# A change to a kernel

A Trainium2 kernel in raw Bass. Each change is traced through the code before it is run; then its result is given, and at the end why.

## The inputs

The reference program's inputs, by name, type and shape:

~~~text
x: float32 [4, 1024, 512]
ctx_1024: float32 [4, 64, 512]
mask_Bx1xSxS2_bf1: bool [4, 1, 1024, 64]
L0_attn_W_in: float32 [1024, 512]
L0_attn_b_in: float32 [1024]
L0_attn_A: float32 [16, 16]
L0_attn_Bm: float32 [16, 512]
L0_attn_Cm: float32 [512, 16]
L0_attn_W_gate: float32 [512, 512]
L0_attn_b_gate: float32 [512]
L0_attn_W_out: float32 [512, 512]
L0_attn_b_out: float32 [512]
L0_xattn_Wq: float32 [512, 512]
L0_xattn_bq: float32 [512]
L0_xattn_Wk: float32 [512, 512]
L0_xattn_bk: float32 [512]
L0_xattn_Wv: float32 [512, 512]
L0_xattn_bv: float32 [512]
L0_xattn_Wo: float32 [512, 512]
L0_xattn_bo: float32 [512]
L0_ffn_weight: float32 [512, 512]
L0_ffn_aux_weight1: float32 [512, 512]
L0_ffn_aux_weight2: float32 [512, 512]
L0_ffn_bias: float32 [512]
L1_attn_Wg: float32 [512, 512]
L1_attn_bg: float32 [512]
L1_attn_Wv: float32 [512, 512]
L1_attn_bv: float32 [512]
L1_attn_Wo: float32 [512, 512]
L1_attn_bo: float32 [512]
L1_xattn_Wq: float32 [512, 512]
L1_xattn_bq: float32 [512]
L1_xattn_Wk: float32 [512, 512]
L1_xattn_bk: float32 [512]
L1_xattn_Wv: float32 [512, 512]
L1_xattn_bv: float32 [512]
L1_xattn_Wo: float32 [512, 512]
L1_xattn_bo: float32 [512]
L1_ffn_w_gate: float32 [1408, 512]
L1_ffn_w_up: float32 [1408, 512]
L1_ffn_w_down: float32 [512, 1408]
~~~

## The kernel

This version passes the check below. Parts that the changes do not touch are left out, as marked.

~~~python
from contextlib import ExitStack
import concourse.bass as bass
from concourse import mybir
F32 = mybir.dt.float32
U32 = mybir.dt.uint32
U8 = mybir.dt.uint8
BF16 = mybir.dt.bfloat16
ALU = mybir.AluOpType
ACT = mybir.ActivationFunctionType
AX = mybir.AxisListType
P = 128
B = 4
T = 1024
D = 512
# ... lines 15 to 17 left out
H = 16
DH = D // H
HC = P // DH
# ... lines 21 to 34 left out
        self.sem = sem
    def at(self, n):
        return max(n, 0)
# ... lines 38 to 45 left out
class Kernel:
    def __init__(self, nc, ctx, a, out):
# ... lines 48 to 50 left out
        self.ones = self.sb(ctx, "ones", [P, P])
# ... lines 52 to 64 left out
        self.four = [ctx.enter_context(nc.psum_tensor(f"bank{i}", [P, 2048], F32)) for i in range(2)]
        self.bank = [self.four[i // 4][:, (i % 4) * 512:(i % 4 + 1) * 512] for i in range(8)]
    def sb(self, ctx, name, shape, dt=F32):
        return ctx.enter_context(self.nc.sbuf_tensor(name, shape, dt))
# ... lines 69 to 93 left out
        sb = lambda n, s: k.sb(ctx, "space_" + n, s)
# ... lines 95 to 127 left out
def prepare(k):
    s = k.tick("const")
    with k.nc.Block() as block:
# ... lines 131 to 137 left out
        def _(e):
            e.memset(k.ones[:, :], 1.0)
            e.memset(k.mhalf[:, :], -0.5)
PIECES = ((0, 512), (512, 512), (1024, FI - 1024))
SLOT = 2 * GT
RING = 16
# ... lines 144 to 146 left out
DOWN_AT = RING * SLOT
# ... lines 148 to 163 left out
def ssm_and_weight_products(k):
    a, bank, w = k.a, k.bank, k.spaces
    HM = H * KPH
    SC5 = float(DH) ** -0.5
    with ExitStack() as ctx:
        sb = lambda n, s, dt=F32: k.sb(ctx, "ssm_" + n, s, dt)
        sem = lambda n: k.tick("ssm_" + n)
# ... lines 171 to 184 left out
        s_zero, s_const, s_small, s_bm, s_wo = (sem(n) for n in ("zero", "one_row_made", "small", "w_Bm", "w_out"))
# ... lines 186 to 190 left out
        s_pm, s_pc, s_mm, s_mc = sem("power_mm"), sem("power"), sem("MT_mm"), sem("MT")
# ... lines 192 to 215 left out
        with k.nc.Block() as block:
            @block.sync
            def _(e):
# ... lines 219 to 229 left out
                e.wait_ge(s_zero.sem, s_zero.at(4))
                e.dma_start(BmP[:, :, 0:ST], chunked(a["L0_attn_Bm_T"])).then_inc(s_bm.sem, 16)
                for b in range(B):
                    q = slice(QB * b, QB * b + ST)
# ... lines 234 to 279 left out
            def _(e):
# ... lines 281 to 312 left out
                def outs(g, r):
                    e.wait_ge(s_mc.sem, s_mc.at(1 + 16 * B))
                    e.wait_ge(s_h.sem, s_h.at((SCAN + 1) * (g + 1)))
                    e.wait_ge(s_sum.sem, s_sum.at(B * g + 2 * r))
                    for b in (2 * r, 2 * r + 1):
                        q = slice(QB * b, QB * b + QB)
                        e.matmul(bank[OUT + b % 2][:, :], Hs[g % 2][q, :], MT[q, :], start=True, stop=True).then_inc(s_o.sem, 1)
                def weights_transposed(g, m, h):
                    if (g, m, h) in TRANSPOSE:
# ... lines 322 to 325 left out
                        if u == 0:
                            e.wait_ge(s_mc.sem, s_mc.at(1))
# ... lines 328 to 381 left out
                def values(b):
                    if b == 0:
                        e.wait_ge(s_lv.sem, s_lv.at(16))
                        e.wait_ge(s_rows.sem, s_rows.at(48))
                    out = turn(V_AT(b))
                    for c in range(C):
                        for r in range(2):
                            e.matmul(out[S2 * r:S2 * r + S2, :], w.cT[:, c, b * S2:(b + 1) * S2], w.WvT[:, c, :], start=(c == 0), stop=False)
                    for r in range(2):
                        mm = e.matmul(out[S2 * r:S2 * r + S2, :], k.ones[0:1, 0:S2], w.bv[0:1, :], start=False, stop=True)
                    mm.then_inc(s_c.sem, 1)
# ... lines 393 to 397 left out
                def strided_outputs(n):
# ... lines 399 to 403 left out
                    for r in range(2):
                        mm = e.matmul(out[HM * r:HM * r + HM, :], k.ones[0:1, 0:HM], w.bo5[0:1, :], start=False, stop=True)
# ... lines 406 to 441 left out
                for b in range(B):
                    values(b)
# ... lines 444 to 463 left out
                e.matmul(out, k.ones[0:1, :], w.lbo[0:1, :], start=False, stop=True).then_inc(s_c.sem, 1)
            @block.scalar
            def _(e):
                def gate_weights(h):
                    x = slice(h * D // 2, (h + 1) * D // 2)
# ... lines 469 to 486 left out
                for g in GROUPS:
# ... lines 488 to 498 left out
                    if g == 0:
                        e.wait_ge(s_mm.sem, s_mm.at(1))
                        e.activation(MT[:, :], bank[WTR][:, :], ACT.Copy).then_inc(s_mc.sem, 1)
                        e.wait_ge(s_mc.sem, s_mc.at(1))
                        for b in range(B):
                            r = QB * b + ST
                            e.dma_start(MT[r:r + 1, :], a["L0_attn_b_out"].rearrange("(a n) -> a n", a=1)).then_inc(s_mc.sem, 16)
# ... lines 506 to 510 left out
                def key_slots(j, m, out, bias):
                    x = done(j)
                    for h in range(HC):
                        q = slice(DH * h, DH * h + DH)
                        x_head = x[q, 0:B * S2].rearrange("p (b m h) -> p b m h", b=B, h=H)[:, :, :, HC * m + h]
                        i = e.activation(out[q, m, :, HC * m + h, :], x_head, ACT.Identity, bias=bias[q, m:m + 1])
                    i.then_inc(s_ce.sem, 1)
                def key_blocks(m):
                    x = done(K_AT(m))
                    for h in range(HC):
                        q = slice(DH * h, DH * h + DH)
# ... lines 522 to 524 left out
                def value_blocks(b):
                    x = done(V_AT(b))
                    for r in range(2):
                        q = slice(S2 * r, S2 * r + S2)
                        i = e.activation(w.VBD[q, b, :, r * DH:(r + 1) * DH], x[q, :].rearrange("p (n r d) -> p n r d", r=2, d=DH)[:, :, r, :],
# ... lines 530 to 555 left out
            def _(e):
                for n, t in enumerate((Pw[0], PwT[0])):
                    e.memset(t[:, :], 0.0).then_inc(s_zero.sem, 1)
                for n, t in enumerate((BmP, CmP)):
                    e.memset(t[:, :, :], 0.0).then_inc(s_zero.sem, 1)
# ... lines 561 to 590 left out
            def _(e):
# ... lines 592 to 682 left out
                for g in range(G + 3):
# ... lines 684 to 707 left out
                    if g == G + 1:
                        e.wait_ge(s_cols.sem, s_cols.at(16 * 5))
                        for c in range(C):
                            e.tensor_scalar(w.bqr[:, c, :], k.ones[:, :], bq5[:, c:c + 1], None, ALU.mult).then_inc(s_bqr.sem, 1)
                        e.wait_ge(s_wst[1].sem, s_wst[1].at(16 * IC))
                        for c in range(C):
                            e.tensor_scalar(w.lbvr[:, c, :], k.ones[:, :], lbv[:, c:c + 1], None, ALU.mult).then_inc(s_lr.sem, 1)
                        e.wait_ge(s_rows.sem, s_rows.at(48))
                        e.tensor_scalar(w.bo5[0:1, :], w.bo5[0:1, :], 1.0 / H, None, ALU.mult).then_inc(s_bs.sem, 1)
def cross_attention_and_linears(k):
    a, bank = k.a, k.bank
    W = H * S2
    NT = B * G
    SC = float(DH) ** -0.5
    with ExitStack() as ctx:
        sb = lambda n, s, dt=F32: k.sb(ctx, "xl_" + n, s, dt)
        sem = lambda n: k.tick("xl_" + n)
# ... lines 725 to 962 left out
                    e.wait_ge(s_a3.sem, s_a3.at(n))
                    e.tensor_tensor(TH[:, :], bank[turn(n + 3, 2)][:, :], lb[:, :], ALU.add).then_inc(s_lbd.sem, 1)
                def added(n):
                    y = x_tile(n)
                    e.wait_ge(s_th.sem, s_th.at(n + 1))
                    e.tensor_tensor(y, TH[:, :], y, ALU.add).then_inc(s_a3.sem, 1)
                    statistics(n, y, st3, mv3, ve3, s_a3, s_t3, s_m3, s_v3, s_r3)
                e.wait_ge(s_bq.sem, s_bq.at(16))
                e.tensor_scalar(bqs[:, :], bq[:, :], SC, None, ALU.mult).then_inc(s_bqs.sem, 1)
                e.wait_ge(s_lb.sem, s_lb.at(32))
                for s in SLOTS:
                    if there(s - 4):
                        biased(s - 4)
                    if there(s - 1):
                        total(s - 1)
                    if there(s - 4):
                        added(s - 4)
                    if there(s):
                        masked(s)
                    if there(s - 4):
                        normal(s - 4, mv3, rs3, s_r3, s_x3)
                    if there(s):
                        shifted(s)
                    if there(s - 2):
                        attended(s - 2)
                        normal(s - 2, mv2, rs2, s_r2, s_x2)
FULL = P + 1
def local_attention(k):
    a, bank = k.a, k.bank
    WIN = 2 * P
    NC, NS = B * C, B * C * G
    AHEAD, LAG, BEFORE = 12, 2, 10
    TILES = 4
    NT = B * G
    assert RING == AHEAD + LAG + 2 and NS % RING == 0 and WIN * HC == SLOT
    HG = G // 2
    with ExitStack() as ctx:
        sb = lambda n, s, dt=F32: k.sb(ctx, "la2_" + n, s, dt)
        sem = lambda n: k.tick("la2_" + n)
        TR = [k.tiles[:, n * SLOT:(n + 1) * SLOT].rearrange("p (h q) -> p h q", h=HC) for n in range(RING)]
        WgT, WvT, bg = k.local_weights
        piece = lambda n, w=1: k.tiles[:, DOWN_AT + n * D:DOWN_AT + (n + w) * D]
        XT = [piece(n).rearrange("p (c t) -> p c t", c=C) for n in range(2)]
        Gs, SG, GH, VS, GQ = ([piece(n + i) for i in range(m)] for n, m in ((2, 2), (4, 1), (5, 2), (7, 2), (9, 2)))
        s2, n2, rn = (sb(n, [P, H]) for n in ("s2", "n2", "rn"))
        nc, ln, yr = (sb(n, [P, G * H]) for n in ("nc", "ln", "yr"))
        y1, y2 = sb("y1", [P, G * H], BF16), sb("y2", [P, G * H], BF16)
        Y3 = sb("Y3", [P, G * H, 3])
        YT = [sb(f"YT{n}", [3 * H, D], BF16) for n in range(2)]
        s_t, s_xc, s_g, s_ga, s_v, s_vc = (sem(n) for n in ("xT_mm", "xT", "g_mm", "g", "v_mm", "v"))
        s_sg, s_s2, s_n2, s_nc, s_r, s_ln, s_gh = (sem(n) for n in (
            "square", "square_sum", "norm2", "norm2_bound", "inv_norm", "log", "unit"))
        s_ys, s_y, s_gt, s_gc, s_yt, s_yc = (sem(n) for n in ("y_step", "y", "unitT_mm", "unitT", "yT_mm", "yT"))
        d_gh, d_v, d_gq, d_y = ([sem(f"stored_{m}{n}") for n in range(2)] for m in ("unit", "v", "unitT", "y"))
        tile_x = lambda m: k.x_tile(m // G, m % G)
        by_tile = lambda ap, m: ap.rearrange("(b c) p t -> b p c t", b=B)[m // G][:, :, (m % G) * P:(m % G + 1) * P]
# ... lines 1019 to 1026 stand in the diff
        S0, CR, MC = sb("S0", [P, WIN]), sb("CR", [P, WIN]), sb("MC", [P, P])
# ... lines 1028 to 1035 stand in the diff
        d_ao = [Tick(d) for d in k.d_ao]
        VB, WoT = k.out_weights
        AE = sb("AE", [P, C, P])
        ste, mve, vee, rse = (sb(n, [P, w]) for n, w in (("ste", 6), ("mve", 2), ("vee", 1), ("rse", 1)))
        s_eb, d_ae, s_eo, s_ea, s_et, s_em, s_ev, s_er, s_ex = (sem(n) for n in (
            "early_biased", "early_load", "early_out", "early_sum", "early_stats", "early_mean", "early_var", "early_rstd", "early_x"))
        LO = 5
        product_at, sum_at, normal_at = ({NS - AHEAD + 2 * (i + 2 * n + 1): n for n in range(EARLY)} for i in range(3))
        s_arg, s_T, s_TM, s_gat = (sem(n) for n in ("arg_mm", "tanh", "tanh_masked", "gathered"))
        s_d, s_u, s_p, s_pm, s_pv, s_pair = (sem(n) for n in ("dot_mm", "u", "exp", "exp_masked", "pv_mm", "pair_mm"))
        s_s0, s_sq, s_ao, s_a0 = (sem(n) for n in ("first_sums", "normaliser", "out", "first_out"))
        s_gs, s_gp, s_z, s_S, s_den, s_u4, s_i0, s_inv = (sem(n) for n in (
            "tile_sums", "pair_sums", "z", "S_mm", "denominator", "fourth_power", "inverse_step", "inverse"))
        s_f0, s_f1, s_f2, s_f3, s_gse = (sem(n) for n in ("half_sum", "sum_inverse", "sum_inverse4", "fitness_share", "scaled"))
        DOT, ARG, WB, PVS = k.four[0], k.four[1][:, 0:1024], 6, 7
        four = lambda x: x.rearrange("p (h q) -> p h q", h=HC)
        cols = lambda t: P if t == G - 1 else WIN
        half_of = lambda h: slice(h * D, h * D + D)
        there = lambda n: 0 <= n < NS
        tile = lambda m: 0 <= m < NT
        s_next = sem("next_stage_weights")
        ROUNDS = range(-AHEAD - 4 * BEFORE - 4, NS + LAG + 2, 2)
        projected = lambda p: (p // 4 + BEFORE, p // 2 % 2)
        batch_next = lambda p: (p + 2) // (G * C) if (p + 2) % (G * C) == 0 and 0 <= p + 2 < NS else None
        batch_of = lambda m: m // G - 1 if m % G == 0 and 0 < m <= NT else None
        at_chunk = lambda p, d: (p - d) // G if (p - d) % G == 0 and 0 <= (p - d) // G < NC else None
        with k.nc.Block() as block:
            @block.sync
            def _(e):
                def load_tile(buffers, sems, src, x):
                    n, t = x // G, x % G
                    e.dma_start(buffers[x % TILES][:, :], src[n][:, t * P:(t + 1) * P]).then_inc(sems[x % TILES].sem, 16)
                def load_gt(n, h):
                    e.dma_start(GT[n % 2][:, h * D:(h + 1) * D], k.GTd[:, n, h * D:(h + 1) * D]).then_inc(d_gt[n % 2][h].sem, 16)
                def load_rows(n):
                    b, c = n // C, n % C
                    for p in range(2):
                        r, y = 2 * QB * (n % 2) + QB * p, 3 * (HC * c + 2 * p)
                        e.dma_start(LR[r:r + 6, :], k.YD[b][y:y + 6, :]).then_inc(d_row[n % 2].sem, 16)
                        for h in range(2):
                            e.dma_start(RR[r + 6:r + 9, h, :], k.YD[b][y + 3 * h:y + 3 * h + 3, :]).then_inc(d_row[n % 2].sem, 16)
                def projections_stored(m, part):
                    if part == 0:
                        if tile(m - 1):
                            n = m - 1
                            e.wait_ge(s_vc.sem, s_vc.at(n + 1))
                            e.dma_start(by_tile(k.VNd, n), VS[n % 2].rearrange("p (c d) -> p c d", c=C)).then_inc(d_v[n % 2].sem, 16)
                        if tile(m - 2):
                            n = m - 2
                            e.wait_ge(s_gc.sem, s_gc.at(n + 1))
                            e.dma_start(k.GTd[:, n // G * C:(n // G + 1) * C, n % G * P:(n % G + 1) * P],
                                        GQ[n % 2].rearrange("p (c t) -> p c t", c=C)).then_inc(d_gq[n % 2].sem, 16)
                        b = batch_of(m - 1)
                        if b is not None:
                            for h in range(2):
                                e.wait_ge(s_yc.sem, s_yc.at(2 * b + h + 1))
                                e.dma_start(k.YD[b][:, half_of(h)], YT[h][:, :]).then_inc(d_y[h].sem, 16)
                    elif tile(m - 1):
                        n = m - 1
                        e.wait_ge(s_gh.sem, s_gh.at(n + 1))
                        e.dma_start(by_tile(k.GNd, n), GH[n % 2].rearrange("p (c d) -> p c d", c=C)).then_inc(d_gh[n % 2].sem, 16)
                def batch_stored(b):
                    for s in (*d_v, *d_gh, *d_gq):
                        e.wait_ge(s.sem, s.at(16 * (G // 2) * (b + 1)))
                    for s in d_y:
                        e.wait_ge(s.sem, s.at(16 * (b + 1)))
                units = k.FW.rearrange("(n i) p d -> n p i d", n=3)
                down_rows = k.FW[2 * IC:3 * IC].rearrange("i p d -> (i p) d")
                def feed_forward_weights(s):
                    for n, last in enumerate(LAST_IN):
                        x = NS - RING + last
                        if s == (x + 3) // 2 * 2:
                            e.wait_ge(s_pv.sem, s_pv.at(x + 1))
                            c, w = PIECES[n]
                            for r, at in enumerate((GATE_AT[n], UP_AT[n])):
                                e.dma_start(k.tiles[:, at:at + C * w].rearrange("p (i d) -> p i d", d=D),
                                            units[r][:, c // P:(c + w) // P, :]).then_inc(k.d_w[n], 16)
                def weights_after_projections(i):
                    if i == 0:
                        for s in (s_v, s_gh, s_s2, s_gt):
                            e.wait_ge(s.sem, s.at(NT))
                    if i < 8:
                        j, q = i // 2, (0, 6, IC)[i % 2:i % 2 + 2]
                        at = DOWN_AT + q[0] * D
                        e.dma_start(k.tiles[32 * j:32 * j + 32, at:at + (q[1] - q[0]) * D].rearrange("p (i d) -> p i d", d=D),
                                    down_rows[32 * (IC * j + q[0]):32 * (IC * j + q[1]), :].rearrange("(i p) d -> p i d", p=32)).then_inc(k.d_wd, 16)
                    elif i == 8:
                        e.dma_start(VB, k.SW[:, VO_AT:FOLDED]).then_inc(s_next.sem, 16)
                    elif i < 11:
                        c = 2 * (i - 9)
                        e.dma_start(WoT[:, c:c + 2, :], chunked(a["L1_attn_Wo_T"])[:, c:c + 2, :]).then_inc(s_next.sem, 16)
                e.wait_ge(s_zero.sem, s_zero.at(2))
                for n in range(2):
                    for p in range(2):
                        r = 2 * QB * n + QB * p
                        e.dma_start(RR[r:r + 3, 0, :], LR[6:9, :]).then_inc(s_one.sem, 16)
                        e.dma_start(RR[r + 3:r + 6, 1, :], LR[6:9, :]).then_inc(s_one.sem, 16)
                for s in ROUNDS:
                    p = s + AHEAD
                    b = batch_next(p)
                    if b is not None:
                        batch_stored(b)
                        if b:
                            e.wait_ge(s_arg.sem, s_arg.at(G * (C * b - 1)))
                        load_rows(C * b)
                    projections_stored(*projected(p))
                    n = at_chunk(p, -G)
                    if n is not None and n % C:
                        e.wait_ge(s_arg.sem, s_arg.at(G * (n - 1)))
                        load_rows(n)
                    for x in (p + 1, p + 2):
                        if there(x):
                            e.wait_ge(s_gat.sem, s_gat.at(x - TILES + 2))
                            load_tile(GN, d_gn, k.GNd, x)
                    for h in range(2):
                        n = at_chunk(p, 4 * h - 2)
                        if n is not None:
                            e.wait_ge(s_d.sem, s_d.at(G * (n - 2) + 4 * h + 4))
                            load_gt(n, h)
                    x = s - LAG - 1
                    if there(x):
                        m = x // 2
                        e.wait_ge(s_ao.sem, s_ao.at(m + 1))
                        if m % HG == 0:
                            e.wait_ge(s_a0.sem, s_a0.at(m // HG + 1))
                        e.dma_start(k.AOd[:, m // HG, (m % HG) * WIN:(m % HG + 1) * WIN], AO[m % 4][:, :]).then_inc(d_ao[m % 4].sem, 16)
                    for x in (s + 1, s + 2):
                        if there(x):
                            y = x - TILES
                            if y % 2:
                                e.wait_ge(s_pv.sem, s_pv.at(y + 2))
                            else:
                                e.wait_ge(s_pair.sem, s_pair.at(y // 2 + 1))
                            load_tile(VN, d_vn, k.VNd, x)
                    if p >= C * G * (B - 1) + 2:
                        weights_after_projections((p - C * G * (B - 1) - 2) // 2)
                    if s + 4 in product_at:
                        n = product_at[s + 4]
                        e.wait_ge(d_ao[0].sem, d_ao[0].at(16 * C * (n + 1)))
                        e.wait_ge(s_eo.sem, s_eo.at(n))
                        e.dma_start(AE[:, :, :], k.AOd[:, n * C:(n + 1) * C, 0:P]).then_inc(d_ae.sem, 16)
                    feed_forward_weights(s)
                e.wait_ge(s_next.sem, s_next.at(48))
            @block.gpsimd
# ... lines 1180 to 1187 stand in the diff
                                pattern=[[1, P]], channel_multiplier=-1).then_inc(s_mc.sem, 1)
                by_head = BO[:, :].rearrange("p (h d) -> p h d", h=HC)
                e.memset(BO[:, :], 1.0).then_inc(s_bo.sem, 1)
                e.wait_ge(s_bo.sem, s_bo.at(1))
                e.affine_select(out=by_head, in_=by_head, compare_op=ALU.is_ge, fill=0.0, base=0,
                                pattern=[[-DH, HC], [0, DH]], channel_multiplier=1).then_inc(s_bo.sem, 1)
                e.wait_ge(s_bo.sem, s_bo.at(2))
                e.affine_select(out=by_head, in_=by_head, compare_op=ALU.is_ge, fill=0.0, base=DH - 1,
                                pattern=[[DH, HC], [0, DH]], channel_multiplier=-1).then_inc(s_bo.sem, 1)
                def own_tile(x, fill):
                    return e.affine_select(out=x[:, :, 0:P], in_=x[:, :, 0:P], compare_op=ALU.is_ge, fill=fill, base=0,
                                           pattern=[[0, HC], [1, P]], channel_multiplier=-1)
                def next_tile(x, fill):
                    return e.affine_select(out=x[:, :, P:WIN], in_=x[:, :, P:WIN], compare_op=ALU.is_ge, fill=fill, base=0,
                                           pattern=[[0, HC], [-1, P]], channel_multiplier=1)
                def mask_tanh(p):
                    e.wait_ge(s_T.sem, s_T.at(p + 1))
                    i = own_tile(TR[p % RING], -1.0)
                    if p % G < G - 1:
                        i = next_tile(TR[p % RING], -1.0)
                    i.then_inc(s_TM.sem, 1)
                def mask_exp(x):
                    e.wait_ge(s_p.sem, s_p.at(x + 1))
                    i = own_tile(TR[x % RING], 0.0)
                    if x % G < G - 1:
                        i = next_tile(TR[x % RING], 0.0)
                    i.then_inc(s_pm.sem, 1)
                def inverse_norm(m):
                    e.wait_ge(s_n2.sem, s_n2.at(m + 1))
                    e.wait_ge(s_gh.sem, s_gh.at(m))
                    e.tensor_tensor(rn[:, :], n2[:, :], k.mhalf[:, 0:H], ALU.pow).then_inc(s_r.sem, 1)
                for s in ROUNDS:
                    p = s + AHEAD
                    m, part = projected(p)
                    if there(p):
                        mask_tanh(p)
                    if there(s):
                        mask_exp(s)
                    if there(p):
                        mask_tanh(p + 1)
                    if there(s):
                        mask_exp(s + 1)
                    if part == 1 and tile(m):
                        inverse_norm(m)
                    if s in product_at:
                        x = k.x_tile(product_at[s], 0)
                        e.wait_ge(s_next.sem, s_next.at(48))
                        e.wait_ge(s_t.sem, s_t.at(NT))
                        e.tensor_tensor(x, x, VB[:, BO_AT - VO_AT:FOLDED - VO_AT], ALU.add).then_inc(s_eb.sem, 1)
                    if s in sum_at:
                        e.wait_ge(s_ev.sem, s_ev.at(sum_at[s] + 1))
                        e.wait_ge(s_ex.sem, s_ex.at(sum_at[s]))
                        e.tensor_tensor(rse[:, :], vee[:, :], k.mhalf[:, 0:1], ALU.pow).then_inc(s_er.sem, 1)
            @block.tensor
            def _(e):
                def arguments(p):
                    n, t = p // G, p % G
                    if t == 0:
                        e.wait_ge(d_row[n % 2].sem, d_row[n % 2].at(96 * (n // 2 + 1)))
                        if n == 0:
                            e.wait_ge(s_one.sem, s_one.at(16 * 8))
                    e.wait_ge(s_T.sem, s_T.at(p))
                    for r in range(2):
                        q = slice(2 * QB * (n % 2) + QB * r, 2 * QB * (n % 2) + QB * r + QB)
                        o = bank[4 + r][:, :].rearrange("p (h q) -> p h q", h=2)[:, :, 0:cols(t)]
# ... lines 1253 to 1281 stand in the diff
                    if t in (0, 2):
                        e.wait_ge(s_gse.sem, s_gse.at(2 * n + 1 + t // 2))
                    if t % 2 == 0:
                        e.wait_ge(s_u.sem, s_u.at(x))
                        m, part = projected(x + AHEAD)
                        e.wait_ge(s_xc.sem, s_xc.at(min(m + 1 + part, NT)))
                        e.wait_ge(s_ga.sem, s_ga.at(min(m + part, NT)))
                        e.wait_ge(s_vc.sem, s_vc.at(min(m, NT)))
                        e.wait_ge(s_gc.sem, s_gc.at(min(m - 1, NT)))
                        e.wait_ge(s_yc.sem, s_yc.at(2 * min((m - 1) // G, B)))
                    for h in range(HC):
                        q = slice(DH * h, DH * h + DH)
                        mm = e.matmul(bank[h][:, (t % 2) * WIN:(t % 2) * WIN + cols(t)],
# ... lines 1295 to 1306 stand in the diff
                                      start=False, stop=last)
                    return mm
                def attend(x):
# ... lines 1310 to 1326 stand in the diff
                    if n == 0 and r == 0:
                        e.wait_ge(s_bo.sem, s_bo.at(3))
                    e.matmul(bank[4][:, :], BO[:, :], ZZ[:, half_of(r)], start=True, stop=True).then_inc(s_S.sem, 1)
                def projections(m, part, s):
                    e.wait_ge(s_u.sem, s_u.at(min(s + 2, NS)))
                    if part == 0:
                        e.wait_ge(s_yc.sem, s_yc.at(2 * min((m - 1) // G, B)))
                        if tile(m):
                            e.wait_ge(s_xc.sem, s_xc.at(m + 1))
                            e.wait_ge(s_ga.sem, s_ga.at(m))
                            for c in range(C):
                                mm = e.matmul(bank[1][:, :], XT[m % 2][:, c, :], WgT[:, c, :], start=(c == 0), stop=(c == C - 1))
                            mm.then_inc(s_g.sem, 1)
                        if tile(m + 1):
                            n = m + 1
                            e.wait_ge(s_xc.sem, s_xc.at(n))
                            for c in range(C):
                                mm = e.transpose(bank[0][:, c * P:(c + 1) * P], tile_x(n)[:, c * P:(c + 1) * P], k.ident[:, :])
                            mm.then_inc(s_t.sem, 1)
                    else:
                        if tile(m):
                            e.wait_ge(s_vc.sem, s_vc.at(m))
                            for c in range(C):
                                mm = e.matmul(bank[2][:, :], XT[m % 2][:, c, :], WvT[:, c, :], start=(c == 0), stop=(c == C - 1))
                            mm.then_inc(s_v.sem, 1)
                        if tile(m - 1):
                            n = m - 1
                            e.wait_ge(s_gh.sem, s_gh.at(n + 1))
                            e.wait_ge(s_gc.sem, s_gc.at(n))
                            for c in range(C):
                                mm = e.transpose(bank[3][:, c * P:(c + 1) * P], GH[n % 2][:, c * P:(c + 1) * P], k.ident[:, :])
                            mm.then_inc(s_gt.sem, 1)
                        b = batch_of(m)
                        if b is not None:
                            e.wait_ge(s_y.sem, s_y.at(b + 1))
                            e.wait_ge(s_xc.sem, s_xc.at(min(m + 2, NT)))
                            e.wait_ge(s_ga.sem, s_ga.at(min(m + 1, NT)))
                            for h in range(2):
                                for q in range(HG):
                                    g = HG * h + q
                                    mm = e.transpose(bank[h][0:3 * H, q * P:(q + 1) * P],
                                                     Y3[:, g * H:(g + 1) * H, :].rearrange("p h s -> p (h s)"), k.ident[:, :])
                                mm.then_inc(s_yt.sem, 1)
                def local_out(n):
                    e.wait_ge(s_T.sem, s_T.at(NS))
                    e.wait_ge(s_next.sem, s_next.at(48))
                    e.wait_ge(d_ae.sem, d_ae.at(16 * (n + 1)))
                    e.wait_ge(s_ea.sem, s_ea.at(n))
                    for c in range(C):
                        mm = e.matmul(bank[LO][:, :], AE[:, c, :], WoT[:, c, :], start=(c == 0), stop=(c == C - 1))
                    mm.then_inc(s_eo.sem, 1)
                for s in ROUNDS:
                    p, x = s + AHEAD, s - LAG
                    chains = [(at_chunk(p, 6 + HG * h), h) for h in range(2)]
                    late = any(n is not None for n, _ in chains)
                    if there(s):
                        dots(s)
                        dots(s + 1)
                    if p == 0:
                        e.wait_ge(s_mc.sem, s_mc.at(2))
                        e.matmul(bank[PVS][:, 0:P], k.ones[:, :], MC[:, :], start=True, stop=True).then_inc(s_cm.sem, 1)
                    if there(p) and not late:
                        arguments(p)
                    for n, h in chains:
                        if n is not None:
                            sums(n, h, p)
                    if there(p - 2):
                        gather(p - 2)
                        gather(p - 1)
                    if there(p) and late:
                        for n, h in chains:
                            if n is not None:
                                e.wait_ge(s_den.sem, s_den.at(4 * n + 2 * h + 2))
                        arguments(p)
                    if there(x):
                        attend(x)
                    if there(p):
                        arguments(p + 1)
                    projections(*projected(p), s)
                    if s in product_at:
                        local_out(product_at[s])
                    if there(x):
                        attend(x + 1)
            @block.scalar
            def _(e):
                def tanh(p):
                    t = p % G
                    e.wait_ge(s_arg.sem, s_arg.at(p + 1))
                    e.wait_ge(s_pv.sem, s_pv.at(p - RING + 1))
                    e.activation(TR[p % RING][:, :, 0:cols(t)], four(ARG[:, :])[:, :, 0:cols(t)], ACT.Tanh).then_inc(s_T.sem, 1)
                def exp(x):
                    y = TR[x % RING][:, :, 0:cols(x % G)]
                    e.wait_ge(s_u.sem, s_u.at(x + 1))
                    e.activation(y, y, ACT.Exp).then_inc(s_p.sem, 1)
                def denominator(n, h):
                    e.wait_ge(s_S.sem, s_S.at(2 * n + h + 1))
                    e.wait_ge(s_i0.sem, s_i0.at(2 * n + h))
                    e.activation(UU[:, :], bank[4][:, :], ACT.Square, scale=0.25 / T).then_inc(s_den.sem, 1)
                    e.activation(ZZ[:, half_of(h)], bank[4][:, :], ACT.Identity, bias=k.ones[:, 0:1], scale=-0.25 / T).then_inc(s_den.sem, 1)
                def fourth_power(n, h):
                    e.wait_ge(s_den.sem, s_den.at(4 * n + 2 * h + 1))
                    e.wait_ge(s_d.sem, s_d.at(G * (n - 1)))
                    e.activation(GS[n % 2][:, half_of(h)], UU[:, :], ACT.Square).then_inc(s_u4.sem, 1)
                def normaliser(m):
                    e.wait_ge(s_pair.sem, s_pair.at(m + 1))
                    e.wait_ge(s_ao.sem, s_ao.at(m - 1))
                    if m % HG == 0:
                        e.wait_ge(s_s0.sem, s_s0.at(m // HG + 1))
                        src = S0[:, :]
                    else:
                        src = bank[PVS][:, WIN:2 * WIN]
                    e.activation(SQ[m % 2][:, :], src, ACT.Square, bias=half[:, :], scale=1.0 / FULL).then_inc(s_sq.sem, 1)
                def x_transposed(m):
                    e.wait_ge(s_t.sem, s_t.at(m + 1))
                    e.wait_ge(s_v.sem, s_v.at(m - 1))
                    e.activation(XT[m % 2][:, :, :], bank[0][:, :].rearrange("p (c t) -> p c t", c=C), ACT.Copy).then_inc(s_xc.sem, 1)
                def g_square(m):
                    e.wait_ge(s_ga.sem, s_ga.at(m + 1))
                    e.wait_ge(s_s2.sem, s_s2.at(m))
                    e.activation(SG[0], Gs[m % 2], ACT.Square).then_inc(s_sg.sem, 1)
                def unit_transposed(m):
                    e.wait_ge(s_gt.sem, s_gt.at(m + 1))
                    e.wait_ge(d_gq[m % 2].sem, d_gq[m % 2].at(16 * (m // 2)))
                    e.activation(GQ[m % 2], bank[3][:, :], ACT.Copy).then_inc(s_gc.sem, 1)
                def v_scaled(m):
                    e.wait_ge(s_v.sem, s_v.at(m + 1))
                    e.wait_ge(d_v[m % 2].sem, d_v[m % 2].at(16 * (m // 2)))
                    e.activation(VS[m % 2], bank[2][:, :], ACT.Copy, scale=1.0 / FULL).then_inc(s_vc.sem, 1)
                def logarithms(b):
                    e.wait_ge(s_nc.sem, s_nc.at(G * (b + 1)))
                    e.wait_ge(s_ys.sem, s_ys.at(6 * b))
                    e.activation(ln[:, :], nc[:, :], ACT.Ln, scale=1.0 / EPS_COS).then_inc(s_ln.sem, 1)
                def y_transposed(b):
                    for h in range(2):
                        e.wait_ge(s_yt.sem, s_yt.at(2 * b + h + 1))
                        e.wait_ge(d_y[h].sem, d_y[h].at(16 * b))
                        e.activation(YT[h][:, :], bank[h][0:3 * H, :], ACT.Copy).then_inc(s_yc.sem, 1)
                e.wait_ge(s_con.sem, s_con.at(1))
                for s in ROUNDS:
                    p, x = s + AHEAD, s - LAG
                    m, part = projected(p)
                    b = batch_of(m)
                    first = lambda x: there(x) and x // 2 % HG == 0
                    if first(x - 2):
                        normaliser((x - 2) // 2)
                    if part == 1 and tile(m):
                        g_square(m)
                    for h in range(2):
                        n = at_chunk(p, 6 + HG * h)
# ... lines 1476 to 1497 left out
                    if there(x) and not first(x):
                        normaliser(x // 2)
            @block.vector
            def _(e):
                def scores(x):
                    y = TR[x % RING][:, :, 0:cols(x % G)]
                    d = four(DOT[:, :])[:, :, (x % 2) * WIN:(x % 2) * WIN + cols(x % G)]
                    e.wait_ge(s_d.sem, s_d.at(x - x % 2 + 2))
                    e.scalar_tensor_tensor(out=y, in0=y, scalar=1.0, in1=d, op0=ALU.add, op1=ALU.mult).then_inc(s_u.sem, 1)
                def tile_sums(n, h):
                    tiles = slice(HG * h, HG * h + HG)
                    e.wait_ge(d_gt[n % 2][h].sem, d_gt[n % 2][h].at(16 * (n // 2 + 1)))
                    e.tensor_reduce(gsum[:, tiles], GT[n % 2][:, h * D:(h + 1) * D].rearrange("p (t q) -> p t q", t=HG), AX.X,
                                    ALU.add).then_inc(s_gs.sem, 1)
                    e.wait_ge(s_gs.sem, s_gs.at(2 * n + h + 1))
                    if h == 0:
                        e.tensor_copy(gpair[:, 0:1], gsum[:, 0:1]).then_inc(s_gp.sem, 1)
                        e.tensor_tensor(gpair[:, 1:HG], gsum[:, 0:HG - 1], gsum[:, 1:HG], ALU.add).then_inc(s_gp.sem, 1)
                    else:
                        e.tensor_tensor(gpair[:, HG:G], gsum[:, HG - 1:G - 1], gsum[:, HG:G], ALU.add).then_inc(s_gp.sem, 1)
                def z(n, h):
                    e.wait_ge(s_gp.sem, s_gp.at(3 * n + 2 + h))
                    e.wait_ge(s_gat.sem, s_gat.at(G * n + HG * h + HG))
                    e.wait_ge(s_gse.sem, s_gse.at(2 * n - 1 + h))
                    for t in range(HG * h, HG * h + HG):
                        i = e.scalar_tensor_tensor(out=ZZ[:, t * P:(t + 1) * P], in0=bank[WB][:, (t % HG) * P:(t % HG + 1) * P],
# ... lines 1524 to 1549 left out
                def out(m):
                    y = AO[m % 4]
                    if m % HG == 0:
                        e.wait_ge(s_pair.sem, s_pair.at(m + 1))
                        e.wait_ge(s_sq.sem, s_sq.at(m - HG + 1))
                        e.tensor_tensor(S0[:, :], bank[PVS][:, WIN:2 * WIN], CR[:, :], ALU.mult).then_inc(s_s0.sem, 1)
                    e.wait_ge(s_sq.sem, s_sq.at(m + 1))
                    e.wait_ge(d_ao[m % 4].sem, d_ao[m % 4].at(16 * (m // 4)))
                    e.scalar_tensor_tensor(out=y[:, :], in0=SQ[m % 2][:, :], scalar=0.75, in1=bank[PVS][:, 0:WIN],
                                           op0=ALU.add, op1=ALU.mult).then_inc(s_ao.sem, 1)
                    if m % HG == 0:
# ... lines 1561 to 1574 left out
                def unit(m):
# ... lines 1576 to 1578 left out
                    e.tensor_tensor(heads(GH[m % 2]), heads(Gs[m % 2]),
                                    rn[:, :].unsqueeze(2).to_broadcast([P, H, DH]), ALU.mult).then_inc(s_gh.sem, 1)
# ... lines 1581 to 1612 left out
                def constants():
                    e.memset(CR[:, P:WIN], 1.0)
                    e.wait_ge(s_cm.sem, s_cm.at(1))
                    e.reciprocal(MC[:, :], bank[PVS][:, 0:P]).then_inc(s_con.sem, 1)
                    e.wait_ge(s_con.sem, s_con.at(2))
                    e.tensor_scalar(CR[:, 0:P], MC[:, :], float(FULL), None, ALU.mult).then_inc(s_cr.sem, 1)
                    e.wait_ge(s_cr.sem, s_cr.at(1))
                e.memset(half[:, :], -1.5).then_inc(s_con.sem, 1)
                for s in ROUNDS:
# ... lines 1622 to 1624 left out
                    if p == 0:
                        constants()
# ... lines 1627 to 1637 left out
                    if here(HG) is not None:
                        z(here(HG), 0)
                        tile_sums(here(HG), 1)
# ... lines 1641 to 1659 left out
def attention_outputs_and_feed_forward(k):
    a, bank = k.a, k.bank
# ... lines 1662 to 1665 left out
    with ExitStack() as ctx:
        sb = lambda n, s, dt=F32: k.sb(ctx, "tl_" + n, s, dt)
        sem = lambda n: k.tick("tl_" + n)
# ... lines 1669 to 1707 left out
        rows = lambda n: slice(HM * (n % 2), HM * (n % 2) + HM)
# ... lines 1709 to 1729 left out
        with k.nc.Block() as block:
# ... lines 1731 to 1918 left out
            def _(e):
# ... lines 1920 to 2058 left out
                def last_h(q):
                    (x, w), n, at = PIECES[q], LT, QUANT * q
                    part = slice(x // BLK, (x + w) // BLK)
# ... lines 2062 to 2132 left out
def build(nc, a, out):
    with ExitStack() as ctx:
# ... lines 2135 to 2139 left out
        k.tiles = k.sb(ctx, "tiles", [P, RING * SLOT + BUFFERS * D])
# ... lines 2141 to 2176 left out
~~~

## The check

Each version is built for the chip and then run in the instruction-level simulator with its race detector on. The run must end, and the outputs must be finite and agree with the reference within bounds. A version can fail by a data race, a semaphore race, a deadlock, NaN or inf, wrong values, a read of memory that it has not written, or a refusal by the build. The simulator fills memory that was never written with NaN and refuses most reads of bytes that still belong to an earlier tile.

## Change 1, to the kernel above

~~~diff
--- before.py
+++ after.py
@@ -1019,8 +1019,6 @@
         GN, VN = ([sb(f"{m}{n}", [P, P]) for n in range(TILES)] for m in ("GN", "VN"))
         GT, GS = ([sb(f"{m}{n}", [P, T]) for n in range(2)] for m in ("GT", "GS"))
         LR, RR = sb("LR", [P, T], BF16), sb("RR", [P, 2, T], BF16)
-        ones16 = sb("ones16", [P, DH], BF16)
-        empty = sb("empty", [P, D], BF16)
         ZZ, UU = sb("ZZ", [P, T]), sb("UU", [P, D])
         AO = k.AO
         SQ = [sb(f"SQ{n}", [P, WIN]) for n in range(2)]
@@ -1028,8 +1026,8 @@
         BO, half = sb("BO", [P, P]), sb("half", [P, 1])
         gsum, gpair = sb("gsum", [P, G]), sb("gpair", [P, G])
         S2, S, S4, rS = sb("S2", [P, 2]), sb("S", [P, 1]), sb("S4", [P, 1]), sb("rS", [P, 1])
-        s_zero, s_one, s_bo, s_mc, s_cm, s_cr, s_con, s_begin = (sem(n) for n in (
-            "zero", "ones", "block_ones", "causal", "count_mm", "count", "constants", "begin"))
+        s_zero, s_one, s_bo, s_mc, s_cm, s_cr, s_con = (sem(n) for n in (
+            "zero", "ones", "block_ones", "causal", "count_mm", "count", "constants"))
         d_row = [sem(f"load_rows{n}") for n in range(2)]
         d_gt = [[sem(f"load_gt{n}{h}") for h in range(2)] for n in range(2)]
         d_gn, d_vn = ([sem(f"load_{m}{n}") for n in range(TILES)] for m in ("gn", "vn"))
@@ -1180,8 +1178,6 @@
             def _(e):
                 e.memset(LR[:, :], 1.0).then_inc(s_zero.sem, 1)
                 e.memset(RR[:, :, :], 0.0).then_inc(s_zero.sem, 1)
-                e.memset(ones16[:, :], 1.0).then_inc(s_begin.sem, 1)
-                e.memset(empty[:, :], 0.0).then_inc(s_begin.sem, 1)
                 e.memset(MC[:, :], 1.0).then_inc(s_mc.sem, 1)
                 e.wait_ge(s_mc.sem, s_mc.at(1))
                 e.affine_select(out=MC[:, :], in_=MC[:, :], compare_op=ALU.is_ge, fill=0.0, base=0,
@@ -1253,29 +1249,25 @@
                         mm = e.matmul(o, LR[q, t * P:(t + 1) * P], RR[q, :, t * P:t * P + cols(t)],
                                       start=True, stop=True)
                     mm.then_inc(s_arg.sem, 1)
-                def start_bank(n):
-                    for h in range(HC):
-                        mm = e.matmul(bank[n][DH * h:DH * h + DH, :], ones16[:, :], empty[:, :], start=True, stop=False)
-                    return mm
                 def gather(p):
                     n, t = p // G, p % G
                     if t == 0:
                         e.wait_ge(s_z.sem, s_z.at(2 * n))
-                        start_bank(WB)
                     if t == HG:
                         e.wait_ge(s_z.sem, s_z.at(2 * n + 1))
-                        start_bank(WB)
-                        for h in range(HC):
-                            q = slice(DH * h, DH * h + DH)
-                            e.matmul(bank[WB][q, 0:P], GN[(p - 1) % TILES][:, q], TR[(p - 1) % RING][:, h, P:WIN],
-                                     start=False, stop=False)
                     e.wait_ge(d_gn[p % TILES].sem, d_gn[p % TILES].at(16 * (p // TILES + 1)))
                     e.wait_ge(s_TM.sem, s_TM.at(p + 1))
                     c, w = (t % HG) * P, P if t % HG == HG - 1 else WIN
-                    for h in range(HC):
-                        q = slice(DH * h, DH * h + DH)
-                        mm = e.matmul(bank[WB][q, c:c + w], GN[p % TILES][:, q], TR[p % RING][:, h, 0:w],
-                                      start=False, stop=(t % HG == HG - 1))
+                    for j0, j1 in ((0, P), (P, w)) if t % HG in (1, 2) else ((0, w),):
+                        for h in range(HC):
+                            q = slice(DH * h, DH * h + DH)
+                            mm = e.matmul(bank[WB][q, c + j0:c + j1], GN[p % TILES][:, q], TR[p % RING][:, h, j0:j1],
+                                          start=(t % HG == 0), stop=(t % HG == HG - 1))
+                    if t == HG:
+                        for h in range(HC):
+                            q = slice(DH * h, DH * h + DH)
+                            mm = e.matmul(bank[WB][q, 0:P], GN[(p - 1) % TILES][:, q], TR[(p - 1) % RING][:, h, P:WIN],
+                                          start=False, stop=False)
                     mm.then_inc(s_gat.sem, 1)
                 def dots(x):
                     n, t = x // G, x % G
@@ -1295,12 +1287,12 @@
                                       GT[n % 2][q, t * P:(t + 1) * P], GS[n % 2][q, t * P:t * P + cols(t)],
                                       start=True, stop=True)
                     mm.then_inc(s_d.sem, 1)
-                def values(x, j0, w, last=False):
+                def values(x, j0, w, first=False, last=False):
                     t = x % G
                     c = ((t + j0 // P) % 2) * P
                     for h in range(HC):
                         q = slice(DH * h, DH * h + DH)
-                        e.matmul(bank[PVS][q, c:c + w], VN[x % TILES][:, q], TR[x % RING][:, h, j0:j0 + w], start=False, stop=False)
+                        mm = e.matmul(bank[PVS][q, c:c + w], VN[x % TILES][:, q], TR[x % RING][:, h, j0:j0 + w], start=first, stop=False)
                     for h in range(HC):
                         q = slice(DH * h, DH * h + DH)
                         mm = e.matmul(bank[PVS][q, WIN + c:WIN + c + w], k.ones[:, 0:DH], TR[x % RING][:, h, j0:j0 + w],
@@ -1310,17 +1302,15 @@
                     n, t = x // G, x % G
                     if t % 2 == 0:
                         e.wait_ge(s_ao.sem, s_ao.at(x // 2))
-                        mm = start_bank(PVS)
-                        if t == 0 and x:
-                            mm.then_inc(s_pv.sem, 1)
-                        if t:
-                            values(x - 1, P, P).then_inc(s_pv.sem, 1)
                     e.wait_ge(d_vn[x % TILES].sem, d_vn[x % TILES].at(16 * (x // TILES + 1)))
                     e.wait_ge(s_pm.sem, s_pm.at(x + 1))
                     if t % 2 == 0:
-                        values(x, 0, WIN).then_inc(s_pv.sem, 1)
+                        mm = values(x, 0, WIN, first=True)
+                        if t:
+                            mm = values(x - 1, P, P)
+                        mm.then_inc(s_pv.sem, 1)
                     else:
-                        values(x, 0, P, True).then_inc(s_pair.sem, 1)
+                        values(x, 0, P, last=True).then_inc(s_pair.sem, 1)
                 def sums(n, r, p):
                     e.wait_ge(s_z.sem, s_z.at(2 * n + r + 1))
                     e.wait_ge(s_T.sem, s_T.at(min(p, NS)))
~~~

### Trace

**Step 1. The diff by hunk.**
- Hunk 1 drops the SBUF tensors `ones16` and `empty`.
- Hunk 2 drops semaphore `s_begin`.
- Hunk 3 drops the two gpsimd memsets that fed those names.
- Hunk 4 removes `start_bank`. In `gather` it makes t=0 and t=HG open bank WB (6) with `start=True`, splits the t%HG in (1,2) matmuls into column halves, and moves the spill of tile p-1 behind the tile at t=HG. `s_gat` stays on the last `mm`.
- Hunk 5 gives `values` a `first` flag that becomes `start` on bank PVS (7).
- Hunk 6 has `attend` drop the opening matmul and its increments, place the x-1 spill after tile x, and increment `s_pv` through `mm.then_inc(s_pv.sem, 1)`.

**Step 2. Sizes.** DH=512/16=32, HC=4, G=8 (T/P), C=4, HG=4, NS=4·4·8=128. RING=16 agrees with AHEAD+LAG+2=12+2+2. ROUNDS runs from -12-40-4=-56 in twos.

**Step 3. Removed names.** Is anything left that uses `ones16`, `empty` or `s_begin`? The tensor block is printed in full once the hunks are included, and it has no wait on `s_begin`. No remaining printed line names any of the three. Some lines of the scalar and vector blocks are left out and cannot be checked. The two memsets sat between the RR memset and the MC memset, and neither neighbour depends on them.

**Step 4. Bank WB accumulation.** Does opening with a data matmul lose a partial sum? The output of head h is 32 partitions, exactly one quadrant. The Trainium skill's PSUM page says a `first_mm` clears the bits of the whole 2 KiB bank on the quadrants written.
- t=0: columns 0:256 are written with start, so the bits of 256:512 are clear.
- t=1: c=128. Half (0,128) adds on 128:256, and half (128,256) overwrites 256:384.
- t=2: c=256. It adds on 256:384 and overwrites 384:512.
- t=3: w=128, c=384. It adds.
- t=4: start again on 0:256. Then tile p-1's columns P:WIN add on 0:128, after the start and not before it, so the clear does not erase the spill.
- t=5 to 7 repeat 1 to 3. At t=7 w=P, matching `cols(7)`=128.

Each matmul reads either wholly set or wholly clear columns. At t=4 `mm` is the spill, so `s_gat` also covers its read of GN[(p-1)%4]. The wait on `s_z` still precedes the start. The sums in WB are unchanged.

**Step 5. Bank PVS accumulation.** For even t, `values(x, 0, WIN, first=True)` writes columns 0:256 per quadrant with start. That clears columns 256:512, and the `k.ones` matmuls with `start=False` overwrite 256:512. The spill `values(x-1, P, P)` has c=((t'+1)%2)·P with t' odd, so c=0, and adds on 0:128 and 256:384. For odd x, c=128 and it adds on 128:256 and 384:512. At t=0 there is no spill. No quadrant receives a second start. The numbers are right here too.

**Step 6. PVS against its readers.** `s_ao.at(x // 2)` still precedes the start. The causal count in PVS at p==0 is read by `constants`, in program order before the vector `scores` that gives `s_u`. From there `s_p` and `s_pm` lead to the wait `s_pm.at(x + 1)`, which now stands in front of every write of bank 7 for x=0. That access gained an ordering.

**Step 7. The count of `s_pv`.** How many increments did each even x give, and how many now?
- Before: x=0 gave 1. Each later even x gave 2, one from `start_bank` at t=0 or from the spill otherwise, plus one from tile x. After attend(x) the count was x+1: 1, 3, 5, ...
- Now: a single `mm.then_inc(s_pv.sem, 1)` per even x. After attend(x) the count is x/2+1: 1, 2, 3, 4, 5 at x=0, 2, 4, 6, 8. The final total is 64.

Are the waits rescaled? The scalar line `e.wait_ge(s_pv.sem, s_pv.at(p - RING + 1))` is untouched, and `at` returns `max(n, 0)`. At p=127 it asks for 112. The sync line `e.wait_ge(s_pv.sem, s_pv.at(y + 2))` is untouched, as is `s_pv.at(x + 1)` in `feed_forward_weights`. All other printed tensor lines leave `s_pv` alone. A total of 64 cannot reach 112, so some instruction must stall; the place remains to be found.

**Step 8. Following tanh.** tanh(p) needs count p-15, which attend(2(p-16)) gives.
- tanh(16) needs 1: attend(0), round s=2.
- tanh(17) needs 2: attend(2), round s=4. `arguments(18)` in round 6 waits `s_T` 18, satisfied.
- tanh(18) needs 3: attend(4), round 6. There attend(4) is issued before `arguments(19)`, which waits `s_T` 19. Satisfied.
- tanh(19) needs 4: attend(6), round s=8. In that round p=20. The chains are at p-6=14 and p-10=10, neither divisible by 8, so `late` is false and `arguments(20)` is issued before attend(6). It waits `s_T.at(20)`, which is tanh(19).

The tensor queue waits for tanh(19), the scalar queue waits for `s_pv` 4, and only attend(6), later on the tensor queue, can give it. That is a cycle with no timing in it.

**Step 9. The sync queue.** In round s=4, x=5 has y=1 and needs 3: attend(4), which has VN 4 from round 2, so it gets through. In round s=6, x=7 has y=3 and needs 5: attend(8). That needs VN tile 8, whose load is queued behind the stalled one. This is a second cycle from the same count.

**Step 10. Anything earlier?** The remaining waits on `s_pv` ask for thresholds that are now reached later than before, so TR slots and VN buffers are reused later, never earlier. With single increments on one in-order queue no wait becomes ambiguous. Steps 4 to 6 leave no unwritten PSUM read: z reads WB only after `s_gat` 4, when all 512 columns are written.

**Step 11. Forecast.** The accumulation rewrite holds, but removing `start_bank` removed half of the `s_pv` increments while every wait still counts one per tile. The run should stop around chunk 2, with tensor at `arguments(20)`, scalar at tanh(19) and sync at the load of VN tile 7. It is certain on every schedule, and nothing found comes before it. The forecast is a deadlock.

Verdict before the run: it deadlocks (chance of passing: 2 in 100).

### Result

The version deadlocked.

~~~text
DeadlockException: Deadlock detected!
simulate(): machine quiescent with 6 timeline(s) still parked — deadlock:
  Core 0: ACT waits for PE, PE waits for ACT.
  Core 0: ACT is stuck at I-15173 (Activation, kernel.py:1406): la2_pv_mm (Sem148) is 3 and must be >= 4. PE I-10474 (Matmult, kernel.py:1298) would add 1, but comes 41 instructions after I-10428, where PE is stuck; 60 more instructions would add to it.
  Core 0: PE is stuck at I-10428 (EventSemaphore, just before kernel.py:1286): la2_v (Sem228) is 14 and must be >= 15. ACT I-15176 (Activation, kernel.py:1444) would add 1, but comes 2 instructions after I-15173, where ACT is stuck; 17 more instructions would add to it.
  Core 0: DVE is stuck at I-16711 (EventSemaphore, just before kernel.py:1548): la2_normaliser (Sem145) is 2 and must be >= 3. ACT I-15182 (Activation, kernel.py:1428) would add 1, but comes 6 instructions after I-15173, where ACT is stuck; 61 more instructions would add to it.
  Core 0: PL is stuck at I-8518 (RegisterMove, just before kernel.py:1194): la2_tanh (Sem155) is 19 and must be >= 20. ACT I-15173 (Activation, kernel.py:1406) would add 1, but ACT is stuck at it; 108 more instructions would add to it.
  Core 0: SP is stuck at I-7403 (DMACopy, kernel.py:1065): la2_pv_mm (Sem148) is 3 and must be >= 5. PE I-10474 (Matmult, kernel.py:1298) would add 1, but comes 41 instructions after I-10428, where PE is stuck; 60 more instructions would add to it.
~~~

## Trying a fix

Steps 7 to 9 found this fault: `la2_pv_mm` is `s_pv`, 3 where ACT needs 4 and SP 5. PE stopped earlier than forecast, in `dots(8)`, needing `la2_v` 15. All three printed waits need the per-pair count; a second increment before the spill would release its tile too early.

~~~diff
--- before.py
+++ after.py
@@ -1104,5 +1104,5 @@
                         x = NS - RING + last
                         if s == (x + 3) // 2 * 2:
-                            e.wait_ge(s_pv.sem, s_pv.at(x + 1))
+                            e.wait_ge(s_pv.sem, s_pv.at((x + 3) // 2))
                             c, w = PIECES[n]
                             for r, at in enumerate((GATE_AT[n], UP_AT[n])):
@@ -1162,5 +1162,5 @@
                             y = x - TILES
                             if y % 2:
-                                e.wait_ge(s_pv.sem, s_pv.at(y + 2))
+                                e.wait_ge(s_pv.sem, s_pv.at((y + 3) // 2))
                             else:
                                 e.wait_ge(s_pair.sem, s_pair.at(y // 2 + 1))
@@ -1403,5 +1403,5 @@
                     t = p % G
                     e.wait_ge(s_arg.sem, s_arg.at(p + 1))
-                    e.wait_ge(s_pv.sem, s_pv.at(p - RING + 1))
+                    e.wait_ge(s_pv.sem, s_pv.at((p - RING + 3) // 2))
                     e.activation(TR[p % RING][:, :, 0:cols(t)], four(ARG[:, :])[:, :, 0:cols(t)], ACT.Tanh).then_inc(s_T.sem, 1)
                 def exp(x):
~~~

Tile y is last read by `attend(y)` for even y and by `attend(y + 1)` for odd y, so (y + 3) // 2 names the right increment; tanh(19) now needs 3. Odd tanh waits also cover `attend`'s load and mask waits, which come from earlier rounds. tanh(15) now needs 1, already ordered by `arguments(15)`. The remaining risk is a wait on `s_pv` in a left-out line, or a fault the deadlock hid. Chance of passing: 85 in 100.

The patched version passed the check.

The run confirms that the rescaled waits end the deadlock and that the order of matmuls kept from the change passes; the patched version was not run on a chip. It cures the fault. "Tile y is last read by" `attend(y + 1)` for odd y is false at t=7: no spill follows, so `attend(7)` reads tile 7 last, and the threshold for its slots is later than that read needs. tanh(15) has no earlier tile to protect; its threshold of 1 adds nothing to the order that `arguments(15)` gives. No hunk ran alone.

## Why change 1 failed

A wait is satisfiable only if increments that do not themselves depend on it can reach its threshold. Here the thresholds still counted tiles while the increments counted pairs of tiles; that follows from the code's own arithmetic. Before the change, attend(x) for even x left the count at x+1, 127 in all, so waits scaled per tile matched. A chip would hang as well (not run): the waits are the program's own, and the Trainium skill's page on debugging hangs lists unsatisfiable semaphore waits as a cause.

The trace in hindsight. Step 7 decided it: one increment per even x, total 64, against a wait for 112 in tanh(127). Step 6 is false in "That access gained an ordering": attend(0) already stood behind `dots(2)`, whose wait on `s_u` 2 comes from vector work issued after `constants`.

Step 8 is false in "The tensor queue waits for tanh(19)". PE never reaches `arguments(20)`; it is parked earlier in round s=8, in `dots(8)`. Its ACT side, tanh(19), and attend(6) as the supplier are right.

Step 11 repeats it: "tensor at `arguments(20)`" should be `dots(8)`. It is also false in "removing `start_bank` removed half of the `s_pv` increments": of the 63 lost, `start_bank` carried 15, at t=0 of each chunk but the first, and 48 went when the spill and tile x came to share one increment, as step 7's count shows.

Step 9's second stall holds. It has the same cause, and the patched version does not have it.

The failing run stops too early to judge the bank reasoning of steps 4 and 5; the patched version's pass supports it in the simulator. Step 3 left lines unseen.

To carry over. When an edit merges or removes matmuls that carried semaphore increments, recompute the count after each trip and check every wait on that semaphore, on all engines. Where a threshold no longer names the increment it needs, rescale it, or place increments that make it right again. To name the parked instruction, walk the stalled round from its first wait.
